# A change to a kernel

A Trainium2 kernel in raw Bass. Each change is traced through the code before it is run; then its result is given, and at the end why.

## The inputs

From the reference program:

~~~python
kernel_name = 'mk_cond_seq_d4_seqx_r4_70ffb0'
~~~

The reference program's inputs, by name, type and shape:

~~~text
x: float32 [8, 512, 256]
cond_1024: float32 [8, 256]
condB_cfgscale: float32 [8]
L0_cond_wi: float32 [256, 256]
L0_cond_ni: float32 [256]
L0_cond_wf: float32 [256, 256]
L0_cond_nf: float32 [256]
L0_cond_wg: float32 [256, 256]
L0_cond_ng: float32 [256]
L0_cond_wo: float32 [256, 256]
L0_cond_no_: float32 [256]
L0_cond_gn: float32 [256]
L0_cond_wm1: float32 [2048, 256]
L0_cond_nm1: float32 [256]
L0_cond_wm2: float32 [256, 1024]
L0_cond_nm2: float32 [1024]
L0_cond_wa0: float32 [256, 256]
L0_cond_na0: float32 [256]
L0_cond_wa1: float32 [1792, 256]
L0_cond_na1: float32 [256]
L0_cond_wa2: float32 [256, 896]
L0_cond_na2: float32 [896]
L0_cond_wa3: float32 [1536, 256]
L0_cond_ba3: float32 [1536]
L0_cond_na3: float32 [256]
L0_cond_wr: float32 [1536]
L0_cond_wa4: float32 [1536, 1536]
L0_cond_ba4: float32 [1536]
L0_cond_na4: float32 [1536]
L1_cond_norm_in_w: float32 [256]
L1_cond_pre_w: float32 [256, 256]
L1_cond_harm_w: float32 [256, 16]
L1_cond_harm_b: float32 [256]
L1_cond_style_w: float32 [256, 256]
L1_cond_merge_w: float32 [256, 512]
L1_cond_merge_b: float32 [256]
L1_cond_ffn_w1: float32 [1024, 256]
L1_cond_ffn_b1: float32 [1024]
L1_cond_ffn_w2: float32 [256, 1024]
L1_cond_ffn_b2: float32 [256]
L1_cond_norm_out_w: float32 [256]
L2_cond_norm1_g: float32 [256]
L2_cond_norm1_b: float32 [256]
L2_cond_Wq: float32 [256, 256]
L2_cond_Wk: float32 [256, 256]
L2_cond_Wv: float32 [256, 256]
L2_cond_Wo: float32 [256, 256]
L2_cond_norm2_g: float32 [256]
L2_cond_norm2_b: float32 [256]
L2_cond_W1: float32 [256, 1024]
L2_cond_W2: float32 [1024, 256]
L2_cond_ada_W: float32 [256, 1536]
L2_cond_ada_b: float32 [1536]
L3_cond_Wm: float32 [256, 1536]
L3_cond_bm: float32 [1536]
L3_cond_Lam_re: float32 [64]
L3_cond_Lam_im: float32 [64]
L3_cond_B_re: float32 [64, 256]
L3_cond_B_im: float32 [64, 256]
L3_cond_C_re: float32 [256, 64]
L3_cond_C_im: float32 [256, 64]
L3_cond_D_diag: float32 [256]
L3_cond_log_step: float32 [64]
L3_cond_Wc: float32 [256, 512]
L3_cond_bc: float32 [512]
L3_cond_W1: float32 [256, 1024]
L3_cond_b1: float32 [1024]
L3_cond_W2: float32 [1024, 256]
L3_cond_b2: float32 [256]
~~~

## The kernel

This version passes the check below. Parts that the changes do not touch are left out, as marked.

~~~python
from contextlib import ExitStack
import concourse.bass as bass
from concourse import mybir
P = 128
ALU = mybir.AluOpType
ACT = mybir.ActivationFunctionType
AX = mybir.AxisListType
F32 = mybir.dt.float32
BF16 = mybir.dt.bfloat16
B, L, D = 8, 512, 256
T = L // P
KD = D // P
# ... lines 13 to 19 left out
        self.sem = nc.alloc_semaphore(name)
        self.per, self.step, self.primed = per, step, primed
    def at(self, b, n):
        return b * (self.per * self.step) + (n + self.primed) * self.step
class Chain:
    def __init__(self, eng, sem, b=0, per=0):
        self.eng, self.sem, self.b, self.per, self.n = eng, sem, b, per, 0
    def link(self, instruction):
        self.n += 1
        instruction.then_inc(self.sem, 1)
        self.eng.wait_ge(self.sem, self.b * self.per + self.n if self.per else self.n)
# ... lines 31 to 45 left out
def settle(eng, passed):
    eng.sem_inc(passed[eng.engine], 1)
# ... lines 48 to 76 left out
def setup(nc, io, main, mean, ident, mod0, arena_a, arena_b, arena_c, x_res, x_loaded):
    groups = COND_W + MAIN_W
    with ExitStack() as ctx:
# ... lines 80 to 83 left out
        def sem(name):
            return nc.alloc_semaphore("su_" + name)
        size = [k * n for _, k, n in groups]
        raw4, raw_main = sb("raw4", [P, size[4]]), arena_b
        first4, tern, at = arena_c[:, 0:PIECE].bitcast(BF16), [], size[2]
# ... lines 89 to 91 left out
        raw, at = {2: arena_a[:, 0:size[2]], 4: raw4[:]}, 0
# ... lines 93 to 95 left out
        at = 0
# ... lines 97 to 133 left out
        half_ready, back_ready, ones_ready, ident_cleared, ident_ready = (
            sem("half_ready"), sem("back_ready"), sem("ones_ready"), sem("ident_cleared"), sem("ident_ready"))
# ... lines 136 to 147 left out
        with nc.Block() as block:
# ... lines 149 to 170 left out
            def _(pool):
                gp = nc.gpsimd
                gp.memset(ones[:], 1.0).then_inc(ones_ready, 1)
# ... lines 174 to 178 left out
                gp.memset(half[:], -0.5).then_inc(half_ready, 1)
                pool.wait_ge(half_ready, 1)
# ... lines 181 to 223 left out
            def _(pe):
# ... lines 225 to 252 left out
                pe.wait_ge(ones_ready, 1)
# ... lines 254 to 535 left out
    at, out = 0, {}
# ... lines 537 to 547 left out
def layers01(nc, io, w, mean, ident, mod0, style1, mods, mod2, mod3, prep3, arena_a, arena_b, arena_c, x_res, x_loaded):
    H2 = io["c_harmonics"].shape[0]
    with ExitStack() as ctx:
        def sb(name, shape, dt=F32):
            return ctx.enter_context(nc.sbuf_tensor("l0_" + name, shape, dt))
        def sem(name):
            return nc.alloc_semaphore("l0_" + name)
# ... lines 555 to 562 left out
        half, one = small(B), small(1)
# ... lines 564 to 593 left out
        at = 2304 + 2 * KD * OUT6
# ... lines 595 to 609 left out
        ifg_loaded, vectors_loaded, half_ready, halved = sem("ifg_loaded"), sem("vectors_loaded"), sem("half_ready"), sem("halved")
# ... lines 611 to 642 left out
        small_loaded, weights_loaded, ones_ready, harm_halved, harm_done, tanh_ready, gate_scaled = (
            sem("small_loaded"), sem("weights_loaded"), sem("ones_ready"), sem("harm_halved"), sem("harm_done"), sem("tanh_ready"), sem("gate_scaled"))
# ... lines 645 to 659 left out
        with nc.Block() as block:
# ... lines 661 to 743 left out
            def _(pool):
# ... lines 745 to 749 left out
                gp.memset(half[:], -0.5).then_inc(half_ready, 1)
                gp.memset(one[:], 1.0).then_inc(half_ready, 1)
                gp.memset(ones, 1.0).then_inc(ones_ready, 1)
                pool.wait_ge(half_ready, 2)
# ... lines 754 to 994 left out
            def _(pe):
                for stage, t, e in steps(PE_TURN):
# ... lines 997 to 1073 left out
                    elif stage == "setup":
# ... lines 1075 to 1077 left out
                        pe.wait_ge(ones_ready, 1)
# ... lines 1079 to 1501 left out
                        dve.wait_ge(xb_ready.sem, xb_ready.at(e, t + 1))
                        V.tensor_tensor(x_tile(e, t), psum[:, 6 + t % 2, 0:D], x_tile(e, t), ALU.add).then_inc(x3_ready.sem, 1)
HEADS, HD = 16, D // 16
SROWS = 6 * HD
MROWS = 3
HGROUP = 4
NG = HEADS // HGROUP
UNITS = HEADS * T
BLOCK = 2 * HD
VSTEP = HD + 1
PRE = 3 * HD
Q_ROWS = ((0, 0, 48), (48, 16, 16), (64, 0, 32))
K_ROWS = ((0, 0, 32), (32, 16, 16), (48, 0, 48))
COPIES = 2 * (len(Q_ROWS) + len(K_ROWS))
TURN = (
    ("st", 0, 0), ("turn", 0, 1), ("turn", 1, 1), ("st", 1, 0), ("pv", 15, -1), ("keep", 3, -1), ("st", 2, 0), ("f2", 8, -2), ("nturn", 2, 0),
    ("st", 3, 0), ("outurn", 3, -1), ("nkeep", 2, 0), ("f2", 9, -2), ("divide", 3, -1), ("st", 4, 0), ("qkv", 0, 1), ("rope", 0, 1), ("split", 0, 1),
    ("onturn", 1, -1), ("st", 5, 0), ("pv", 0, 0), ("proj", 0, -1), ("proj", 1, -1), ("mix", 0, -1), ("st", 6, 0), ("st", 7, 0), ("f2", 10, -2),
    ("qkv", 1, 1), ("rope", 1, 1), ("qturn", 0, 1), ("proj", 2, -1), ("proj", 3, -1), ("st", 8, 0), ("mix", 1, -1), ("st", 9, 0), ("kturn", 0, 1),
    ("split", 1, 1), ("f2", 11, -2), ("end", 2, -2), ("pv", 1, 0), ("st", 10, 0), ("st", 11, 0), ("stats2", 0, -1), ("qkv", 2, 1), ("rope", 2, 1),
    ("qturn", 1, 1), ("f2", 12, -2), ("st", 12, 0), ("st", 13, 0), ("kturn", 1, 1), ("split", 2, 1), ("dup", 0, 1), ("hn", 0, -1), ("f2", 13, -2),
    ("qkv", 3, 1), ("rope", 3, 1), ("qturn", 2, 1), ("pv", 2, 0), ("st", 14, 0), ("st", 15, 0), ("kturn", 2, 1), ("f2", 14, -2), ("st", 16, 0),
    ("turn2", 0, -1), ("st", 17, 0), ("pv", 3, 0), ("split", 3, 1), ("turn2", 1, -1), ("qturn", 3, 1), ("f2", 15, -2), ("end", 3, -2), ("st", 18, 0),
    ("st", 19, 0), ("kturn", 3, 1), ("f1", 0, -1), ("st", 20, 0), ("st", 21, 0), ("s", 48, 0), ("s", 49, 0), ("f1", 1, -1), ("s", 50, 0),
    ("s", 51, 0), ("f1", 2, -1), ("s", 52, 0), ("s", 53, 0), ("f1", 3, -1), ("s", 54, 0), ("keep", 0, 0), ("s", 55, 0), ("f1", 4, -1), ("s", 56, 0),
    ("s", 57, 0), ("pv", 4, 0), ("s", 58, 0), ("gate2", 0, -1), ("st", 22, 0), ("s", 59, 0), ("f1", 5, -1), ("s", 60, 0), ("s", 61, 0),
    ("f1", 6, -1), ("s", 62, 0), ("s", 63, 0), ("npart", 3, 0), ("st", 23, 0), ("f1", 7, -1), ("st", 24, 0), ("s", 0, 1), ("s", 1, 1), ("st", 25, 0),
    ("pv", 5, 0), ("s", 2, 1), ("st", 26, 0), ("s", 3, 1), ("f2", 0, -1), ("s", 4, 1), ("s", 5, 1), ("f2", 1, -1), ("s", 6, 1), ("st", 27, 0),
    ("s", 7, 1), ("outurn", 0, 0), ("divide", 0, 0), ("st", 28, 0), ("st", 29, 0), ("s", 8, 1), ("s", 9, 1), ("pv", 6, 0), ("s", 10, 1),
    ("st", 30, 0), ("st", 31, 0), ("dup", 1, 1), ("s", 11, 1), ("nturn", 3, 0), ("nkeep", 3, 0), ("s", 12, 1), ("st", 32, 0), ("gate1", 0, 0),
    ("st", 33, 0), ("s", 13, 1), ("pv", 7, 0), ("keep", 1, 0), ("s", 14, 1), ("st", 34, 0), ("s", 15, 1), ("st", 35, 0), ("f2", 2, -1),
    ("npart", 0, 1), ("s", 16, 1), ("st", 36, 0), ("s", 17, 1), ("st", 37, 0), ("pv", 8, 0), ("st", 38, 0), ("s", 18, 1), ("s", 19, 1),
    ("f2", 3, -1), ("end", 0, -1), ("nturn", 0, 1), ("st", 39, 0), ("s", 20, 1), ("outurn", 1, 0), ("s", 21, 1), ("st", 40, 0), ("st", 41, 0),
    ("divide", 1, 0), ("s", 22, 1), ("pv", 9, 0), ("st", 42, 0), ("st", 43, 0), ("s", 23, 1), ("s", 24, 1), ("f2", 4, -1), ("nkeep", 0, 1),
    ("st", 44, 0), ("st", 45, 0), ("s", 25, 1), ("s", 26, 1), ("pv", 10, 0), ("s", 27, 1), ("st", 46, 0), ("s", 28, 1), ("f2", 5, -1), ("s", 29, 1),
    ("st", 47, 0), ("s", 30, 1), ("st", 48, 0), ("s", 31, 1), ("npart", 1, 1), ("st", 49, 0), ("pv", 11, 0), ("s", 32, 1), ("st", 50, 0),
    ("s", 33, 1), ("onturn", 0, 0), ("nturn", 1, 1), ("s", 34, 1), ("st", 51, 0), ("s", 35, 1), ("keep", 2, 0), ("st", 52, 0), ("s", 36, 1),
    ("f2", 6, -1), ("s", 37, 1), ("st", 53, 0), ("s", 38, 1), ("nkeep", 1, 1), ("pv", 12, 0), ("s", 39, 1), ("s", 40, 1), ("st", 54, 0),
    ("st", 55, 0), ("ln1", 0, 2), ("f2", 7, -1), ("s", 41, 1), ("s", 42, 1), ("st", 56, 0), ("st", 57, 0), ("pv", 13, 0), ("st", 58, 0),
    ("st", 59, 0), ("s", 43, 1), ("s", 44, 1), ("outurn", 2, 0), ("divide", 2, 0), ("st", 60, 0), ("st", 61, 0), ("s", 45, 1), ("xn", 0, 2),
    ("pv", 14, 0), ("st", 62, 0), ("st", 63, 0), ("s", 46, 1), ("s", 47, 1), ("npart", 2, 1), ("end", 1, -1))
TAIL = (
    ("f2", 8, -2), ("pv", NG * T - 1, -1), ("keep", NG - 1, -1), ("f2", 9, -2), ("outurn", NG - 1, -1), ("divide", NG - 1, -1), ("onturn", 1, -1),
    ("f2", 10, -2), ("proj", 0, -1), ("proj", 1, -1), ("mix", 0, -1), ("f2", 11, -2), ("end", 2, -2), ("proj", 2, -1), ("proj", 3, -1), ("mix", 1, -1),
    ("stats2", 0, -1), ("f2", 12, -2), ("hn", 0, -1), ("f2", 13, -2), ("turn2", 0, -1), ("f2", 14, -2), ("turn2", 1, -1), ("f2", 15, -2),
    ("end", 3, -2), ("gate2", 0, -1), *(("f1", n, -1) for n in range(KF)),
    *(item for t in range(T) for item in (*(("f2", 4 * t + q, -1) for q in range(4)), ("end", t, -1))))
def attention_order(b):
    return [(stage, n, b + ahead) for stage, n, ahead in (TAIL if b == B else TURN) if 0 <= b + ahead < B]
def layer2(nc, io, ident, nT, mods, mod2, mod3, prep3, arena_a, arena_b, arena_c, x_res):
    with ExitStack() as ctx:
        def sb(name, shape, dt=F32):
            return ctx.enter_context(nc.sbuf_tensor("l2_" + name, shape, dt))
        def sem(name):
            return nc.alloc_semaphore("l2_" + name)
        def sig(name, per=T, step=1):
            return Signal(nc, "l2_" + name, per, step)
        weights = attention_weights(arena_a)
        w_qkv, w_o, w_1, w_2, cos, sin = (weights[name] for name in ("qkv", "o", "1", "2", "cos", "sin"))
        used = ARENA_A - 3 * D
        gate, add2 = [arena_a[:, used + i * D:used + (i + 1) * D] for i in range(2)], arena_a[:, used + 2 * D:used + 3 * D]
        small = Small(sb("small", [P, 192]))
        scale1, shift1, scale2, shift2 = (mods[:, i, :, :] for i in range(4))
        bn1, mv1, var1, rstd1 = small(T, 6), small(T, 2), small(T), small(T)
        bn2, mv2, var2, rstd2 = small(T, 6), small(T, 2), small(T), small(T)
        half, mx, rd = small(T), small(T, HEADS), small(T, HGROUP)
        identb = sb("identb", [P, P], BF16)
        half_b = HEADS * L // 2
        first_q, first_k = (arena_b[0:SROWS + MROWS, i * half_b:(i + 1) * half_b].bitcast(BF16).rearrange("p (h l) -> p h l", h=HEADS) for i in range(2))
        qT = [first_q, sb("qT1", [SROWS + MROWS, HEADS, L], BF16)]
        kT = [first_k, sb("kT1", [SROWS + MROWS, HEADS, L], BF16)]
        v = [sb(f"v{i}", [P, T, VSTEP * HEADS + BLOCK - VSTEP]) for i in range(2)]
        prob = sb("prob", [P, 2, T, L])
        gu = sb("gu", [P, KF, L])
        early = arena_c[:].bitcast(BF16).rearrange("p (i h l) -> p i h l", i=2, h=8)
        part = sb("part", [P, 2, HEADS, 3, HD], BF16)
        xn, xT = sb("xn", [P, T, D]), sb("xT", [P, KD, L])
        rc, rs = (xn[:, 2 * i:2 * i + 2, :].rearrange("p a (h d) -> p (a h) d", d=HD) for i in range(2))
        tokens, turned_over = sb("tokens", [P, T, D]), sb("turned_over", [P, KD, L])
        ou, add1 = arena_b[:, 2 * half_b:2 * half_b + L], view(arena_b, 2 * half_b + L, 2, D)
# ... lines 1582 to 1588 stand in the diff
        qk_turned, early_ready, dup_loaded = sig("qk_turned", 2 * T), sig("early_ready", 2 * T), sig("dup_loaded", 2 * COPIES, 16)
        s_ready, max_ready, npart_ready, n_turned, nT_ready = (
            sig("s_ready", UNITS), sig("max_ready", UNITS), sig("npart_ready", NG), sig("n_turned", NG), sig("nT_ready", NG))
        nm_loaded = sig("nm_loaded", NG * MROWS, 16)
        st_ready, exp_ready, pv_ready = sig("st_ready", UNITS), sig("exp_ready", UNITS), sig("pv_ready", NG * T)
        ou_ready, ou_turned, on_ready = sig("ou_ready", NG), sig("ou_turned", NG), sig("on_ready", NG)
        on_turned, onT_ready = sig("on_turned", KD), sig("onT_ready", KD)
        proj_ready, add1_ready, x1_ready = sig("proj_ready"), sig("add1_ready", 2), sig("x1_ready")
        stats2, rstd2_ready, xn2_ready, turned2, hT_ready = sig("stats2"), sig("rstd2_ready", 1), sig("xn2_ready"), sig("turned2", KD), sig("hT_ready", KD)
        f1_ready, gu_ready, f2_ready, add2_ready, x_ready = sig("f1_ready", KF), sig("gu_ready", KF), sig("f2_ready"), sig("add2_ready"), sig("x_ready")
        dve_step, pool_step = sem("dve_step"), sem("pool_step")
        def bf(a):
            return psum[:, a, :].bitcast(BF16)
        def x_tile(e, t):
            return x_res[:, (e * T + t) * D:(e * T + t + 1) * D]
        def turns():
            for b in range(-1, B + 1):
                yield from attention_order(b)
        def value_bank(g):
            return 5 if g == NG - 1 else 6
        def mlp_bank(e, t):
            return 5 + t % 2 if e == B - 1 else 5 if t < 2 else 1
        with nc.Block() as block:
            @block.sync
            def _(sp):
                for stage, n, e in turns():
                    if stage in ("gate1", "gate2"):
                        i = 0 if stage == "gate1" else 1
                        done = (add1_ready, add2_ready)[i]
                        if e:
                            sp.wait_ge(done.sem, done.at(e, 0))
                        sp.dma_start(gate[i][:], mod2[e:e + 1, i * D:(i + 1) * D].to_broadcast([P, D])).then_inc(gate_loaded[i].sem, 16)
                    elif stage == "dup":
                        sp.wait_ge(early_ready.sem, early_ready.at(e, T * (n + 1)))
                        if e >= 2:
                            sp.wait_ge(st_ready.sem, st_ready.at(e - 2, UNITS))
                        cols = slice(n * (L // 2), (n + 1) * (L // 2))
                        for i, copies in enumerate((Q_ROWS, K_ROWS)):
                            for to, at, many in copies:
                                for odd in range(2):
                                    sp.dma_start((qT, kT)[i][e % 2][to:to + many, odd:HEADS:2, cols],
                                                 early[odd * PRE + at:odd * PRE + at + many, i, :, cols]).then_inc(dup_loaded.sem, 16)
                    elif stage == "nkeep":
                        sp.wait_ge(nT_ready.sem, nT_ready.at(e, n + 1))
                        for j in range(MROWS):
                            sp.dma_start(qT[e % 2][SROWS + j:SROWS + j + 1, n * HGROUP:(n + 1) * HGROUP, :],
                                         nT[j * HGROUP:(j + 1) * HGROUP, :]).then_inc(nm_loaded.sem, 16)
                pre = "L3_cond_"
                sp.wait_ge(st_ready.sem, st_ready.at(B - 2, UNITS))
                sp.dma_start(view(arena_b, 0, KD, FF), io[pre + "W1"].rearrange("(k p) n -> p k n", p=P)).then_inc(next_loaded, 16)
                sp.dma_start(view(arena_b, KD * FF, KF, D), io[pre + "W2"].rearrange("(k p) n -> p k n", p=P)).then_inc(next_loaded, 16)
                for i in range(2):
                    at = GATE_AT + i * B * D
                    sp.dma_start(view(arena_b, at, B, D), mod3.rearrange("(a b) n -> a b n", a=1)[:, :, i * D:(i + 1) * D].to_broadcast([P, B, D])).then_inc(next_loaded, 16)
                sp.wait_ge(dup_loaded.sem, dup_loaded.at(B, 0))
                sp.dma_start(arena_c[:, 0:PREP3], prep3).then_inc(next_loaded, 16)
                sp.dma_start(arena_c[:, B2_AT:B2_AT + D], row_of(io[pre + "b2"]).to_broadcast([P, D])).then_inc(next_loaded, 16)
                sp.dma_start(arena_c[:, B1_AT:B1_AT + KF], io[pre + "b1_col"]).then_inc(next_loaded, 16)
                sp.wait_ge(next_loaded, 16 * 7)
            @block.gpsimd
# ... lines 1649 to 1662 stand in the diff
                        step.link(pool.tensor_scalar(var[:], moments[:, :, 1], 1.0, 1e-5, ALU.mult, ALU.add))
                        pool.tensor_tensor(root[:], var[:], half[:], ALU.pow).then_inc(ready.sem, 1)
                    elif stage == "mix":
                        pool.wait_ge(add1_ready.sem, add1_ready.at(e, n + 1))
                        for t in range(2):
                            pool.tensor_tensor(x_tile(e, 2 * n + t), x_tile(e, 2 * n + t), add1[:, t, :], ALU.add).then_inc(x1_ready.sem, 1)
                    elif stage == "end":
                        pool.wait_ge(add2_ready.sem, add2_ready.at(e, n + 1))
                        pool.tensor_tensor(x_tile(e, n), x_tile(e, n), add2[:], ALU.add).then_inc(x_ready.sem, 1)
            @block.scalar
            def _(act):
                for stage, n, e in turns():
                    if stage == "st":
                        s, j = n // HGROUP, n % HGROUP
                        act.wait_ge(st_ready.sem, st_ready.at(e, n + 1))
                        if j == 0 and (s >= 2 or e):
                            act.wait_ge(pv_ready.sem, pv_ready.at(e, s - 1))
                        act.activation(prob[:, s % 2, j, :], psum[:, 2 + n % 2, :], ACT.Exp, scale=float(HD) ** -0.5).then_inc(exp_ready.sem, 1)
                    elif stage == "keep":
                        act.wait_ge(pv_ready.sem, pv_ready.at(e, T * (n + 1)))
                        if n or e:
                            act.wait_ge(ou_turned.sem, ou_turned.at(e, n))
                        act.activation(ou[:], psum[:, 4, :], ACT.Copy).then_inc(ou_ready.sem, 1)
                    elif stage == "onturn":
                        act.wait_ge(on_turned.sem, on_turned.at(e, n + 1))
                        act.activation(turned_over[:, n, :], psum[:, 6 - n, :], ACT.Copy).then_inc(onT_ready.sem, 1)
                    elif stage == "turn2":
                        act.wait_ge(turned2.sem, turned2.at(e, n + 1))
                        act.activation(turned_over[:, n, :], psum[:, 5, :], ACT.Identity, scale=scale2[:, n, e:e + 1],
                                       bias=shift2[:, n, e:e + 1]).then_inc(hT_ready.sem, 1)
                    elif stage == "f1":
                        act.wait_ge(f1_ready.sem, f1_ready.at(e, n + 1))
                        act.activation(gu[:, n, :], psum[:, 5 + n % 2, :], ACT.Gelu).then_inc(gu_ready.sem, 1)
                    elif stage == "turn":
                        act.wait_ge(turned.sem, turned.at(e, n + 1))
                        act.activation(xT[:, n, :], psum[:, 6 + n, :], ACT.Identity, scale=scale1[:, n, e:e + 1],
                                       bias=shift1[:, n, e:e + 1]).then_inc(xT_ready.sem, 1)
                    elif stage == "qkv":
# ... lines 1701 to 1708 stand in the diff
                        i = 0 if stage == "qturn" else 1
                        if n == 0 and e:
                            act.wait_ge(dup_loaded.sem, dup_loaded.at(e, 0))
                        act.wait_ge(qk_turned.sem, qk_turned.at(e, 2 * n + i + 1))
                        act.activation(early[0:2 * PRE, i, :, tok(n)], bf(0)[0:2 * PRE, :].rearrange("p (h n) -> p h n", h=8),
                                       ACT.Copy).then_inc(early_ready.sem, 1)
            @block.tensor
            def _(pe):
# ... lines 1717 to 1722 stand in the diff
                            pe.wait_ge(exp_ready.sem, exp_ready.at(e, n - 1))
                        head = s // T * HGROUP + j
                        pe.matmul(psum[:, 2 + n % 2, :], kT[e % 2][:, head, tok(s % T)], qT[e % 2][:, head, :], start=True, stop=True).then_inc(st_ready.sem, 1)
                    elif stage == "pv":
                        g, kt = n // T, n % T
                        pe.wait_ge(exp_ready.sem, exp_ready.at(e, HGROUP * (n + 1)))
                        if kt == 0 and (g or e):
                            pe.wait_ge(ou_ready.sem, ou_ready.at(e, g))
                        for j in range(HGROUP):
                            at = (g * HGROUP + j) * VSTEP
                            last = pe.matmul(psum[j * BLOCK:(j + 1) * BLOCK, 4, :], v[e % 2][:, kt, at:at + BLOCK], prob[:, n % 2, j, :],
                                             start=(kt == 0), stop=(kt == T - 1), tile_position=(0, j * BLOCK))
                        last.then_inc(pv_ready.sem, 1)
                    elif stage == "outurn":
                        pe.wait_ge(ou_ready.sem, ou_ready.at(e, n + 1))
                        if n == 0 and e:
                            pe.wait_ge(gu_ready.sem, gu_ready.at(e - 1, KF))
                        elif n == 0:
                            pe.wait_ge(r_ready.sem, r_ready.at(e + 1, T))
                        elif n == NG - 1 and e:
                            pe.wait_ge(add2_ready.sem, add2_ready.at(e - 1, 2))
                        elif n == 1:
                            pe.wait_ge(on_ready.sem, on_ready.at(e, 1))
                        elif n == 2:
                            pe.wait_ge(onT_ready.sem, onT_ready.at(e, 1))
                        for t in range(T):
                            last = turn(nc, psum[:, value_bank(n), tok(t)], ou[:, tok(t)], ident[:])
                        last.then_inc(ou_turned.sem, 1)
                    elif stage == "onturn":
                        pe.wait_ge(on_ready.sem, on_ready.at(e, 2 * (n + 1)))
                        for t in range(T):
                            last = turn(nc, psum[:, 6 - n, tok(t)], tokens[:, t, tok(n)], ident[:])
                        last.then_inc(on_turned.sem, 1)
                    elif stage == "proj":
                        if n == 0:
                            pe.wait_ge(onT_ready.sem, onT_ready.at(e, KD))
                        elif n == 2:
                            pe.wait_ge(add1_ready.sem, add1_ready.at(e, 1))
                        mm(nc, psum[:, 5, n % 2 * D:(n % 2 + 1) * D], [(turned_over[:, k, tok(n)], w_o[:, k, :]) for k in range(KD)]).then_inc(proj_ready.sem, 1)
                    elif stage == "turn2":
                        if n == 0:
                            pe.wait_ge(xn2_ready.sem, xn2_ready.at(e, T))
                        else:
                            pe.wait_ge(hT_ready.sem, hT_ready.at(e, n))
                        for t in range(T):
                            last = turn(nc, psum[:, 5, tok(t)], tokens[:, t, tok(n)], ident[:])
                        last.then_inc(turned2.sem, 1)
                    elif stage == "f1":
                        if n == 0:
                            pe.wait_ge(hT_ready.sem, hT_ready.at(e, KD))
                        elif n == 1:
                            if e + 2 < B:
                                pe.wait_ge(r_ready.sem, r_ready.at(e + 2, T))
                            pe.wait_ge(on_ready.sem, on_ready.at(e, NG))
                        else:
                            pe.wait_ge(gu_ready.sem, gu_ready.at(e, n - 1))
                        mm(nc, psum[:, 5 + n % 2, :], [(w_1[:, k, tok(n)], turned_over[:, k, :]) for k in range(KD)]).then_inc(f1_ready.sem, 1)
                    elif stage == "f2":
                        t, q = n // 4, n % 4
                        if n == 0:
                            pe.wait_ge(gu_ready.sem, gu_ready.at(e, KF))
                        elif q == 0 and e == B - 1:
                            pe.wait_ge(add2_ready.sem, add2_ready.at(e, t - 1))
                        elif q == 0 and t == 2:
                            pe.wait_ge(max_ready.sem, max_ready.at(min(e + 2, B - 1), 48 if e + 2 < B else UNITS))
                        elif q == 0:
                            pe.wait_ge(add2_ready.sem, add2_ready.at(e, t))
                        for f in (2 * q, 2 * q + 1):
                            last = pe.matmul(psum[:, mlp_bank(e, t), 0:D], gu[:, f, tok(t)], w_2[:, f, :], start=(f == 0), stop=(f == KF - 1))
                        if q == 3:
                            last.then_inc(f2_ready.sem, 1)
                    elif stage == "turn":
                        if n == 0:
                            pe.wait_ge(xn_ready.sem, xn_ready.at(e, T))
                            if e >= 2:
                                pe.wait_ge(on_ready.sem, on_ready.at(e - 2, NG - 1))
                        elif e:
                            pe.wait_ge(nT_ready.sem, nT_ready.at(e - 1, NG - 2))
                        for t in range(T):
                            last = turn(nc, psum[:, 6 + n, tok(t)], xn[:, t, tok(n)], ident[:])
# ... lines 1803 to 1813 left out
                    elif stage in ("qturn", "kturn"):
# ... lines 1815 to 1817 left out
                        else:
                            pe.wait_ge(parts_ready.sem, parts_ready.at(e, n + 1))
# ... lines 1820 to 1823 left out
                            else:
                                pe.wait_ge(identb_ready, 1)
# ... lines 1826 to 1828 left out
                    elif stage == "s":
# ... lines 1830 to 1839 left out
                        pe.matmul(psum[:, n % 2, :], qT[e % 2][0:SROWS, n // T, tok(n % T)], kT[e % 2][0:SROWS, n // T, :],
                                  start=True, stop=True).then_inc(s_ready.sem, 1)
                    elif stage == "nturn":
# ... lines 1843 to 1849 left out
                        for t in range(T):
                            last = turn(nc, bf(7)[0:MROWS * HGROUP, 512 + t * P:512 + (t + 1) * P], npart[:, t, :, :].rearrange("p a h -> p (a h)"), identb[:])
                        last.then_inc(n_turned.sem, 1)
            @block.vector
            def _(dve):
# ... lines 1855 to 1869 left out
                for stage, n, e in turns():
# ... lines 1871 to 1883 left out
                    elif stage == "nkeep":
                        dve.wait_ge(n_turned.sem, n_turned.at(e, n + 1))
                        if n or e:
                            dve.wait_ge(nm_loaded.sem, nm_loaded.at(e, MROWS * n))
                        dve.tensor_copy(nT[:], bf(7)[0:MROWS * HGROUP, 512:1024]).then_inc(nT_ready.sem, 1)
# ... lines 1889 to 1917 left out
                    elif stage == "xn":
                        dve.wait_ge(parts_ready.sem, parts_ready.at(e, 0))
                        normed(e, xn, mv1, rstd1, rstd_ready, xn_ready)
                    elif stage == "rope":
                        dve.wait_ge(qkv_ready.sem, qkv_ready.at(e, n + 1))
                        if n or e:
                            dve.wait_ge(parts_ready.sem, parts_ready.at(e, n))
# ... lines 1925 to 1933 left out
                    elif stage == "split":
# ... lines 1935 to 1943 left out
                        dve.tensor_copy(rest, rc).then_inc(parts_ready.sem, 1)
def layer3(nc, ident, passed, mods, arena_b, arena_c, x_res, out):
    with ExitStack() as ctx:
        def sb(name, shape, dt=F32):
            return ctx.enter_context(nc.sbuf_tensor("l3_" + name, shape, dt))
        def sem(name):
            return nc.alloc_semaphore("l3_" + name)
# ... lines 1951 to 1957 left out
        half, half_ready = sb("half", [P, T]), sem("half_ready")
# ... lines 1959 to 1963 left out
        add, add2 = sb("add", [P, T, D]), sb("add2", [P, T, D])
# ... lines 1965 to 1977 left out
        with nc.Block() as block:
# ... lines 1979 to 2012 left out
            def _(pool):
                pool.memset(half[:], -0.5).then_inc(half_ready, 1)
                pool.wait_ge(half_ready, 1)
                pool.sem_inc(y_ready.sem, 1)
# ... lines 2017 to 2127 left out
            def _(dve):
                dve.sem_inc(add2_ready.sem, 1)
# ... lines 2130 to 2133 left out
def build(nc, io, out, layers=(0, 1, 2, 3)):
    with ExitStack() as ctx:
# ... lines 2136 to 2138 left out
        nT = sb("max_rows", [MROWS * HGROUP, L], BF16)
# ... lines 2140 to 2180 left out
def load(nc, ident, src, x_res):
    with nc.semaphore("x_in_loaded") as x_loaded, nc.semaphore("ident_cleared") as ident_cleared, nc.Block() as block:
# ... lines 2183 to 2237 left out
~~~

## The check

Each version is built for the chip and then run in the instruction-level simulator with its race detector on. The run must end, and the outputs must be finite and agree with the reference within bounds. A version can fail by a data race, a semaphore race, a deadlock, NaN or inf, wrong values, a read of memory that it has not written, or a refusal by the build. The simulator fills memory that was never written with NaN and refuses most reads of bytes that still belong to an earlier tile.

## Change 1, to the kernel above

~~~diff
--- before.py
+++ after.py
@@ -1582,7 +1582,8 @@
         nres = sb("nres", [P, T, 2, HGROUP])
         npart = sb("npart", [P, T, MROWS, HGROUP], BF16)
         psum = ctx.enter_context(nc.psum_tensor("l2_psum", [P, 8, 512], F32))
-        half_ready, identb_ready, ones_ready, next_loaded = sem("half_ready"), sem("identb_ready"), sem("ones_ready"), sem("next_loaded")
+        half_ready, identb_ready, values_cleared, ones_ready, next_loaded = (
+            sem("half_ready"), sem("identb_ready"), sem("values_cleared"), sem("ones_ready"), sem("next_loaded"))
         gate_loaded = [sig("gate1_loaded", 1, 16), sig("gate2_loaded", 1, 16)]
         stats, rstd_ready, xn_ready, turned, xT_ready = sig("stats"), sig("rstd_ready", 1), sig("xn_ready"), sig("turned", KD), sig("xT_ready", KD)
         qkv_ready, v_ready, r_ready, roped, parts_ready = sig("qkv_ready"), sig("v_ready"), sig("r_ready"), sig("roped"), sig("parts_ready")
@@ -1649,14 +1650,17 @@
             def _(pool):
                 nc.gpsimd.memset(half[:], -0.5).then_inc(half_ready, 1)
                 nc.gpsimd.tensor_copy(identb[:], ident[:]).then_inc(identb_ready, 1)
+                nc.gpsimd.memset(v[0][:], 1.0).then_inc(values_cleared, 1)
                 pool.wait_ge(half_ready, 1)
+                pool.wait_ge(values_cleared, 1)
                 step = Chain(pool, pool_step)
                 for stage, n, e in (("ln1", 0, 0), ("ones", 0, 0), *turns()):
                     if stage == "ones":
-                        for i in range(2):
-                            step.link(nc.gpsimd.memset(v[i][:], 1.0))
-                            step.link(nc.gpsimd.memset(kT[i][SROWS:SROWS + MROWS, :, :], 1.0))
-                        pool.sem_inc(ones_ready, 1)
+                        pool.wait_ge(parts_ready.sem, parts_ready.at(e, T))
+                        step.link(nc.gpsimd.memset(kT[0][SROWS:SROWS + MROWS, :, :], 1.0))
+                        step.link(nc.gpsimd.memset(v[1][:], 1.0))
+                        nc.gpsimd.memset(kT[1][SROWS:SROWS + MROWS, :, :], 1.0).then_inc(ones_ready, 1)
+                        pool.wait_ge(ones_ready, 1)
                     elif stage in ("ln1", "stats2"):
                         counted, moments, var, root, ready = ((stats, mv1, var1, rstd1, rstd_ready) if stage == "ln1" else (stats2, mv2, var2, rstd2, rstd2_ready))
                         pool.wait_ge(counted.sem, counted.at(e, T))
@@ -1701,8 +1705,8 @@
                         act.wait_ge(qkv_ready.sem, qkv_ready.at(e, n + 1))
                         if n == 0 and e >= 2:
                             act.wait_ge(pv_ready.sem, pv_ready.at(e - 2, NG * T))
-                        elif n == 0 and e == 0:
-                            act.wait_ge(ones_ready, 1)
+                        elif n == 0:
+                            act.wait_ge((values_cleared, ones_ready)[e], 1)
                         values = v[e % 2][:, n, 0:HEADS * VSTEP].rearrange("p (h c) -> p h c", c=VSTEP)[:, :, 0:HD]
                         act.activation(values, psum[:, 7, 0:D].rearrange("p (h d) -> p h d", h=HEADS), ACT.Copy).then_inc(v_ready.sem, 1)
                     elif stage in ("qturn", "kturn"):
@@ -1717,6 +1721,8 @@
                 for stage, n, e in turns():
                     if stage == "st":
                         s, j = n // HGROUP, n % HGROUP
+                        if e == 0 and n == 0:
+                            pe.wait_ge(ones_ready, 1)
                         if s % T == 0 and j == 0:
                             pe.wait_ge(nm_loaded.sem, nm_loaded.at(e, MROWS * (s // T + 1)))
                         if n >= 2 or e:
~~~

### Trace

1. The hunks.
- Hunk 1: adds the semaphore `values_cleared`.
- Hunk 2 (GpSimd): `memset(v[0][:], 1.0)` moves to the head of the stream, increments `values_cleared`, and is waited on there. The "ones" stage gains `pool.wait_ge(parts_ready.sem, parts_ready.at(e, T))` and fills `kT[0]` rows 96 to 98, `v[1]` and `kT[1]` rows 96 to 98. The last memset increments `ones_ready`, replacing `pool.sem_inc(ones_ready, 1)`, and `pool.wait_ge(ones_ready, 1)` follows.
- Hunk 3 (ScalarE, "qkv"): for `n == 0`, element 0 waits on `values_cleared` and element 1 on `ones_ready`.
- Hunk 4 (TensorE, "st"): the first "st" of element 0 waits on `ones_ready`.

2. The new wait value. The tuple `("ones", 0, 0)` gives e = 0. `parts_ready` is `sig("parts_ready")` with per = T = 4 and step 1. If `primed` is 0, `at(0, 4)` = 0·4 + 4 = 4. The default of `primed` is in the left-out lines 13 to 19. `sig` does not pass it, and `dve.wait_ge(parts_ready.sem, parts_ready.at(e, 0))` in "xn" at e = 0 precedes every split. The printed increment is `dve.tensor_copy(rest, rc).then_inc(parts_ready.sem, 1)`, once per "split". GpSimd therefore stops until splits 0 to 3 of element 0 have finished on VectorE.

3. GpSimd order. The stream runs the head, then "ln1" for e = 0, then "ones", then `turns()`. `turns()` starts at b = -1 and keeps items with `0 <= b + ahead < B`, that is ahead = 1 (e = 0) and ahead = 2 (e = 1). GpSimd handles only ln1, stats2, mix and end. At b = -1 its only item is `("ln1", 0, 2)`, for e = 1, because mix, stats2 and end carry ahead -1 or -2. Besides the fills of "ones" and `ones_ready`, only "ln1" of element 1 and later work sit behind the new wait.

4. Can the four splits of element 0 finish without anything behind that wait? The b = -1 order for e = 0 is turn 0, turn 1, qkv 0, rope 0, split 0, qkv 1, rope 1, qturn 0, kturn 0, split 1, qkv 2, rope 2, qturn 1, kturn 1, split 2, dup 0, qkv 3, rope 3, qturn 2, kturn 2, split 3.
- VectorE needs `rstd_ready` of element 0 for its `xn`. GpSimd raises it in "ln1", before "ones".
- VectorE's use of element 1's `rstd1` is `("xn", 0, 2)`, near the end of the turn, after split 3.
- Rope waits on `qkv_ready` from TensorE and on `parts_ready.at(e, n)`, VectorE's own earlier splits.

The VectorE prologue (1855 to 1869) and the split body (1935 to 1943) are left out. No printed VectorE line waits on `ones_ready`.

5. The ScalarE link in that cycle. TensorE writes the v columns of qkv into bank 7, which ScalarE empties and signals with `v_ready`. Had ScalarE still waited on `ones_ready` at e = 0, n = 0, the chain would be: ScalarE waits on GpSimd, GpSimd waits on split 3, split 3 waits on qkv 3, and qkv 3 needs bank 7 freed by ScalarE. Hunk 3 breaks it. `(values_cleared, ones_ready)[0]` is `values_cleared`, which the head memset raises with no wait before it. Indexing is safe: `n == 0 and e >= 2` takes the first branch, so the tuple sees only e = 0 and 1.

6. The TensorE link. The new `pe.wait_ge(ones_ready, 1)` sits in "st" with e = 0, n = 0. All "st" items have ahead 0, so the first comes at b = 0, after every qkv, qturn and kturn of b = -1. TensorE cannot block split 3 through it. ScalarE's wait for e = 1 is `("qkv", 0, 1)` at b = 0, also after split 3 of element 0. Each semaphore gets exactly one increment, to 1, and every waiter asks for 1. No cycle forms from the printed lines.

7. `v[0]`. The memset writes all [128, 4, 17·16 + 32 − 17 = 287] values.
- First later writer: ScalarE's `activation(values, psum[:, 7, 0:D]...)` at e = 0, n = 0, behind `values_cleared`. Tiles n = 1 to 3 come later in the same ScalarE stream, behind that wait.
- First reader: the "pv" matmul at b = 0. TensorE has already passed `ones_ready`, which GpSimd raises after its own `pool.wait_ge(values_cleared, 1)`, so the ones columns are in place.
- Timing against earlier layers: the memset now starts before "ln1" waits on `stats`. `v[0]` is a fresh `sb` tensor, and the head already writes fresh tensors with `memset(half[:], -0.5)` and `tensor_copy(identb[:], ...)` at the same point. `v[0]` shares no bytes with them.

8. `v[1]`. Its memset goes through `step.link`, so GpSimd waits for it to complete before it issues the `kT[1]` memset. `ones_ready` fires on completion of that last memset, so value 1 covers `kT[0]`, `v[1]` and `kT[1]`. ScalarE's first write to `v[1]` (e = 1, n = 0) waits on it. Before the change that write was covered through the e = 0 wait. The new `elif n == 0` makes it explicit.

9. `kT` rows 96 to 98. SROWS = 6·16 = 96 and MROWS = 3.
- Other writers: "dup" follows `K_ROWS`, rows 0–31, 32–47 and 48–95. None reaches row 96. The "nkeep" DMAs write rows 96 to 98 of `qT`, not `kT`.
- The "s" matmul reads `kT[e % 2][0:SROWS, ...]`, rows 0 to 95 only. The 48 "s" items of element 0 at b = -1 can overlap the memset without touching its partitions.
- The "st" matmul reads `kT[e % 2][:, head, tok(s % T)]`, all 99 rows. Before, the order came through ScalarE's old wait on `ones_ready`. That path is gone for e = 0, and hunk 4 replaces it with a direct wait. "st" at e = 1 on `kT[1]` comes later in TensorE's stream, behind the same wait.
- `kT[0]` is `first_k`, `arena_b` columns 4096 to 8191 (half_b = 16·512/2). `ou` begins at column 8192 and `add1` behind it, at column 8704. The memset runs later than before, so it stays ordered after any earlier user of the arena. The preload into `arena_b` for layer 3 waits on `st_ready.at(B - 2, UNITS)`, far behind `ones_ready`.

10. GpSimd neighbours. The Trainium skill's "GPSIMD Engine Reference" warns that consecutive Pool instructions do not order the Q7 cores against each other. The three head instructions write three different tensors. `half` is read in "ln1" after `half_ready`. The closing `pool.wait_ge(ones_ready, 1)` makes the unlinked memset finish before "ln1" of element 1.
- The `Chain` has per = 0, so it waits on `self.n`. "ln1" links 1, "ones" links 2 and 3 (formerly 2 to 5), and the next "ln1" links 4. Count and increments drop together.
- All memsets target SBUF with unchanged operand shapes, and the start partition 96 is a quadrant boundary.

11. Weighing. The riskiest new access is TensorE's read of `kT[0]` rows 96 to 98 in the first "st", closed by `pe.wait_ge(ones_ready, 1)`. The possible deadlock through bank 7 is closed by the switch to `values_cleared`. The remaining doubt lies in the left-out VectorE and TensorE lines. On the printed code, the forecast is a pass.

Verdict before the run: it passes the check (chance of passing: 85 in 100).

### Result

The version passed the check.

## Why change 1 passed

A near version failed with a data race:

~~~text
RaceCondition: Serialization hazard (Pool instruction with Q7 core 0 writing SBUF partitions 96-111 then Pool instruction with Q7 core 6 writing SBUF partitions 96-111): the earlier instruction is Pool instruction #545 and engine Pool is only synchronized with Pool instructions through #544 when the current instruction issues; two Q7 cores both reading, or both writing, the same 16 SBUF partitions at the same time can corrupt data and hang the Pool engine (seen on trn2 hardware). Make the Pool engine wait for the earlier instruction's completion before it issues the current one.
Earlier instruction:
[cut]
~~~

From that version to this one:

~~~diff
--- before.py
+++ after.py
@@ -1661,4 +1661,5 @@
                         step.link(nc.gpsimd.memset(v[1][:], 1.0))
                         nc.gpsimd.memset(kT[1][SROWS:SROWS + MROWS, :, :], 1.0).then_inc(ones_ready, 1)
+                        pool.wait_ge(ones_ready, 1)
                     elif stage in ("ln1", "stats2"):
                         counted, moments, var, root, ready = ((stats, mv1, var1, rstd1, rstd_ready) if stage == "ln1" else (stats2, mv2, var2, rstd2, rstd2_ready))
~~~

The closest point of failure is the end of the "ones" stage. The first three new fills are waited on through `values_cleared` and `step.link`, but `memset(kT[1][SROWS:SROWS + MROWS, :, :], 1.0).then_inc(ones_ready, 1)` is not linked. Its operand starts at partition 96 (SROWS = 6·16), and Q7 cores are counted from the operand's start partition, so core 0 writes in partitions 96-111. The next Pool compute is "ln1" of element 1, `pool.tensor_scalar(var[:], ...)` on a `small` view of a tile with P partitions starting at 0, where core 6 writes 96-111.

The rule comes from the message: two Q7 cores writing the same 16 partitions at once can corrupt data and hang the Pool engine, whichever tensors they write. The near version lacked `pool.wait_ge(ones_ready, 1)`, and its message shows that pair of cores, synchronized only through #544 against an earlier #545. The message does not name the pair, but #545 is likely the `kT[1]` memset and #544 the linked `v[1]` memset. The wait on `stats` counts other work and does not cover it.

Before the change `step.link` waited on every memset of the "ones" stage. Now `pool.wait_ge(ones_ready, 1)` does so for the last. A chip run: not run.

The trace in hindsight. One claim is false: step 2 cites the wait on `parts_ready.at(e, 0)` in "xn" at e = 0, but the only "xn" item is `("xn", 0, 2)`, so the printed loop over `turns()` reaches that stage first at e = 1, after split 3 of element 0. Step 10 decided it: it named `pool.wait_ge(ones_ready, 1)` as finishing the unlinked memset before "ln1" of element 1. It did not state the hazard of cores 0 and 6 on partitions 96-111, and "three different tensors" clears the head only because all three operands start at partition 0. Step 11 ranked the "st" read as riskiest, while the near run points at the Pool pair. Step 2 (default of `primed`) and steps 4 to 6 (the bank 7 wait, the VectorE prologue) rested on left-out lines. The run ended, which settles the deadlock doubt in the simulator.

To carry over. When a GpSimd instruction loses its completion wait, compare its start partition with that of the next GpSimd compute instruction.
